# A change to a kernel

A Trainium2 kernel in raw Bass for eight cores. Each change is traced through the code before it is run; then its result is given, and at the end why.

## The inputs

The reference program's inputs, by name, type and shape, before any split over the cores:

~~~text
x: float32 [4, 512, 512]
ctx_2048: float32 [4, 512, 512]
L0_attn_Wq: float32 [512, 512]
L0_attn_bq: float32 [512]
L0_attn_Wk: float32 [512, 512]
L0_attn_bk: float32 [512]
L0_attn_Wv: float32 [512, 512]
L0_attn_bv: float32 [512]
L0_attn_Wo: float32 [512, 512]
L0_attn_bo: float32 [512]
L0_ffn_gate_w: float32 [2816, 512]
L0_ffn_down_w: float32 [512, 1408]
L0_ffn_gate_norm_w: float32 [512]
L0_ffn_down_norm_w: float32 [1408]
L1_attn_W_qkv: float32 [512, 6144]
L1_attn_conv_w: float32 [6144, 1, 4]
L1_attn_W_z: float32 [512, 2048]
L1_attn_W_b: float32 [512, 16]
L1_attn_W_a: float32 [512, 16]
L1_attn_dt_bias: float32 [16]
L1_attn_A_log: float32 [16]
L1_attn_norm_weight: float32 [128]
L1_attn_W_out: float32 [2048, 512]
L1_xattn_Wh: float32 [4, 128, 128]
L1_xattn_wg_w: float32 [512, 512]
L1_xattn_wo_w: float32 [512, 512]
L1_xattn_gn_gamma: float32 [512]
L1_xattn_gn_beta: float32 [512]
L1_ffn_Wc: float32 [1024, 512]
L1_ffn_temperature: float32 []
L1_ffn_genes: float32 [1024, 64]
L1_ffn_Wd: float32 [512, 64]
L1_ffn_Wu: float32 [512, 64]
L1_ffn_norm_w: float32 [512]
L1_ffn_scale: float32 []
~~~

## The kernel

This version passes the check below. Parts that the changes do not touch are left out, as marked.

~~~python
from contextlib import ExitStack
import numpy as np
import concourse.bass as bass
from concourse import mybir
F32 = mybir.dt.float32
BF16 = mybir.dt.bfloat16
ALU = mybir.AluOpType
ACT = mybir.ActivationFunctionType
AX = mybir.AxisListType
P = 128
CORES = 8
B, SEQ, D = 4, 512, 512
OWN = SEQ // CORES
OWN_TILES = B * OWN // P
# ... lines 15 to 23 left out
class Steps:
    def __init__(self, sem, names):
        self.sem, self.names, self.last = sem, list(names), -1
        assert len(set(self.names)) == len(self.names)
    def start(self):
        return self.sem, len(self.names)
    def step(self, name):
        self.last = (self.last + 1) % len(self.names)
        assert self.names[self.last] == name, (self.names[self.last], name)
        return self.sem, 1
    def now(self, i, name):
        return self.sem, max(i * len(self.names) + len(self.names) + self.names.index(name) + 1, 1)
    def before(self, i, name):
        return self.now(i - 1, name)
def each(name, n):
    return [f"{name}{i}" for i in range(n)]
def wide(ap, n):
    return ap.unsqueeze(2).to_broadcast([ap.shape[0], ap.shape[1], n])
# ... lines 42 to 44 left out
        def sb(name, shape, dt=F32):
            return ctx.enter_context(nc.sbuf_tensor("la_" + name, shape, dt))
# ... lines 47 to 50 left out
        x_t = [sb(f"x_t{d}", [P, KT, SEQ]) for d in range(2)]
# ... lines 52 to 58 left out
        def sem(name):
            return ctx.enter_context(nc.semaphore("la_" + name))
# ... lines 61 to 262 left out
        def sb(name, shape, dt=F32):
            return ctx.enter_context(nc.sbuf_tensor("xa_" + name, shape, dt))
# ... lines 265 to 272 left out
        def sem(name):
            return ctx.enter_context(nc.semaphore("xa_" + name))
# ... lines 275 to 278 left out
        pe_turn = Steps(sem("pe_turn"), [f"turn{j}{g}" for j, g in groups])
# ... lines 280 to 298 left out
        def has(t):
            return 0 <= t < TILES
# ... lines 301 to 323 left out
                pool.tensor_tensor(x_tok[:, t, :], x_tok[:, t, :], mixed[:, :], ALU.add).then_inc(*res_did.step("did"))
# ... lines 325 to 501 left out
                dve.tensor_tensor(mixed[:, :], mix_bank[:, :], spread[:, :], ALU.mult).then_inc(*mixed_did.step("did"))
# ... lines 503 to 581 left out
    S = 2
    with ExitStack() as ctx:
        def sb(name, shape, dt=F32):
            return ctx.enter_context(nc.sbuf_tensor("tf_" + name, shape, dt))
# ... lines 586 to 589 left out
        tanh = [sb(f"tanh{k}", [P, CHUNK]) for k in range(2)]
        h, square = [[sb(f"h{s}{d}", [P, INTER]) for s in range(S)] for d in range(2)], sb("square", [P, INTER])
# ... lines 592 to 604 left out
        def sem(name):
            return ctx.enter_context(nc.semaphore("tf_" + name))
        norms_in, ident_ready, std_did, rstd_did, shift_did = (sem(n) for n in ("norms_in", "ident_ready", "std_did", "rstd_did", "shift_did"))
        PAIRS = TILES // S
# ... lines 609 to 614 left out
        act_input, act_gate, act_output = (Steps(sem(n), names) for n, names in (
            ("act_input", both("round", "xq", "xq_t")), ("act_gate", parts("tanh")[0:5] + ["square0"] + parts("tanh")[5:] + both("square")[1:] + both("std")),
            ("act_output", ["round0", "round1", "hq0", "hq_t0", "hq1", "hq_t1"])))
        dve_input, dve_gate, dve_output = (Steps(sem(n), names) for n, names in (
            ("dve_input", [f"{n}{s}" for s in range(S) for n in ("xn", "max", "scale", "half")]),
            ("dve_gate", parts("gated", "h")),
            ("dve_output", [f"{n}{s}" for s in range(S) for n in ("max", "rms", "scale", "back")] + both("hq_t")
             + [f"{n}{s}" for s in range(S) for n in ("res", "stats", "moments", "kept")])))
        pool_input, pool_gate, pool_output = (Steps(sem(n), names) for n, names in (
            ("pool_input", both("clip")), ("pool_gate", both("hn")), ("pool_output", both("clip"))))
        block = ctx.enter_context(nc.Block())
        def has(i):
            return 0 <= i < PAIRS
# ... lines 628 to 777 left out
                def output(step, s):
                    if has(i):
                        step(i, s)
# ... lines 781 to 882 left out
                def output(step, s):
                    if has(i):
                        step(i, s)
# ... lines 886 to 911 left out
def delta_attention(nc, A, x_tok, x_own, squares, columns, psum, later):
    H, C, S, TAPS, HP = 16, TPB, 2, 4, P // 2
    PAIRS = H * B // S
    Q, K, V, Z = range(4)
    HALO = OWN + TAPS - 1
# ... lines 917 to 921 left out
    KEYS, TOKENS, VALUES, GRAMS, SCALES, HEADS = 5, 5, 4, 4, 8, 3
    SOLVED = 3
    with ExitStack() as outer:
        x_t = outer.enter_context(nc.sbuf_tensor("da_x_t", [P, KT, B, SEQ], F32))
        sum_q = outer.enter_context(nc.sbuf_tensor("da_sum_q", [P, OWN_TILES, H], F32))
        sum_o = outer.enter_context(nc.sbuf_tensor("da_sum_o", [P, OWN_TILES, H], F32))
        norm_col = outer.enter_context(nc.sbuf_tensor("da_norm_col", [P, 1], F32))
        w_out_in = outer.enter_context(nc.semaphore("da_w_out_in"))
        o_own = x_tok[:, 0:TILES // 2, :].rearrange("p t d -> p (t d)").rearrange("p (a h n) -> p a h n", a=OWN_TILES, h=H)
        n_both = [x_tok[:, TILES // 2 + d * S:TILES // 2 + (d + 1) * S, :].rearrange("p s (c n) -> p s c n", c=C) for d in range(GRAMS)]
        w_out = x_t[:, :, :, :].rearrange("p c b n -> p (c b) n")
        with ExitStack() as ctx:
            def sb(name, shape, dt=F32):
                return ctx.enter_context(nc.sbuf_tensor("da_" + name, shape, dt))
            def sem(name):
                return ctx.enter_context(nc.semaphore("da_" + name))
            def two(name, shape, dt=F32):
                return [sb(f"{name}{s}", shape, dt) for s in range(S)]
# ... lines 940 to 943 left out
            g_log, neg_decay, decay_end = (sb(n, [P, TILES, H]) for n in ("g_log", "neg_decay", "decay_end"))
            own_decay = sb("own_decay", [P, OWN_TILES, H])
# ... lines 946 to 950 left out
            sums, eps_sums, inv_sums = (sb(n, [P, S, C]) for n in ("sums", "eps_sums", "inv_sums"))
# ... lines 952 to 959 left out
            w_ba = v_tok[3][:, 0, 0, :].rearrange("p (c n) -> p c n", c=KT)
# ... lines 961 to 1003 stand in the diff
            blocks_in_did, inverses_out = sem("blocks_in_did"), sem("inverses_out")
            grams_out, u_in = ([sem(f"{n}{d}") for d in range(2)] for n in ("grams_out", "u_in"))
            block = ctx.enter_context(nc.Block())
            def blocks(ap):
                return ap.rearrange("p (c n) -> p c n", n=P)
# ... lines 1009 to 1011 left out
            def has(i):
                return 0 <= i < PAIRS
            def at(i, s):
                return i // 2, i % 2 * 2 + s
            def chunks_of(i, s, ap):
                h, b = at(i, s)
                return ap[:, b * C:(b + 1) * C, h]
# ... lines 1019 to 1021 left out
            def own_rows(s):
                return slice(s * OWN, (s + 1) * OWN)
            def keys(i, s, c):
                return k_feat[i % KEYS][:, s, c * P:(c + 1) * P]
# ... lines 1026 to 1032 left out
            def _(sp):
# ... lines 1034 to 1077 left out
                for h in range(2):
                    weights_of(h)
# ... lines 1080 to 1086 stand in the diff
                    if it % 2 == 1 and has(it - 3):
                        inverses_of(it // 2 - 1)
# ... lines 1089 to 1095 left out
                sp.wait_ge(*pe_project[1].now(PAIRS - 1, "v"))
                sp.wait_ge(*pe_query.now(H - 1, "z"))
# ... lines 1098 to 1104 stand in the diff
                    if n >= 8:
                        pe.wait_ge(*(dve_pre if n % 2 else act_pre).now(0, f"x_t{n - 8}"))
# ... lines 1107 to 1155 left out
                def turn_v(i, s):
                    pe.wait_ge(*dve_project[s].now(i, "silu_v"))
                    pe.wait_ge(*(act_turn[0].now(i, "v_tok") if s else dve_turn[1].now(i, "n_t")))
                    for c in range(C):
# ... lines 1160 to 1182 stand in the diff
                        pe.wait_ge(*dve_turned.now(i, "t"))
                        pe.wait_ge(*dve_invert[s].now(i - 1, "u_decay"))
# ... lines 1185 to 1191 left out
                def off_both(i, s, l):
# ... lines 1193 to 1200 left out
                    for left, right in pairs_of(l):
                        for c in range(C):
                            mm = pe.matmul(out[left, C * HP + c * z:C * HP + (c + 1) * z], y[s][right, c, :],
# ... lines 1204 to 1222 stand in the diff
                    pe.wait_ge(*act_scan[s].now(i, f"rest{c}"))
                    pe.matmul(first[s], k_tok[i % TOKENS][:, s, c, :], rest[s][:, :], start=True, stop=True) \
                        .then_inc(*pe_scan[s].step(f"grow{c}"))
                def recall(i, s, c):
# ... lines 1227 to 1244 stand in the diff
                    pe.wait_ge(*dve_project[0].now(2 * h + 1, "tap_v3"))
# ... lines 1246 to 1252 stand in the diff
                for it in range(PAIRS + SOLVED + 1):
                    a, n, r = it, it - SOLVED, it - SOLVED - 1
                    def products(s, which, *steps):
                        if has(a):
                            project(a, s, which, steps)
                    def scan(i, step, *args):
                        if has(i):
# ... lines 1260 to 1319 stand in the diff
                for n in range(0, TILES, 2):
                    act.wait_ge(*pe_pre.now(0, f"x_t{n}"))
# ... lines 1322 to 1353 left out
                def tanh(i, s, n, name):
                    act.wait_ge(*dve_project[s].now(i, f"tap_{name}3"))
                    act.wait_ge(*(dve_project[s].now(i, "silu_k") if n else dve_project[s].now(i - 1, "silu_v")))
                    act.activation(half_tanh[s][:, :], v_feat[s][:, :] if n else k_feat[i % KEYS][:, s, :], ACT.Tanh, scale=0.5) \
                        .then_inc(*act_project[s].step(f"tanh_{name}"))
                def turned_k(i, s):
# ... lines 1360 to 1365 stand in the diff
                    act.wait_ge(*act_root.now(i - 1, "root"))
                    for c in range(C):
# ... lines 1368 to 1376 left out
                def turned_v(i, s):
                    act.wait_ge(*pe_turn[s].now(i, "v"))
                    act.wait_ge(*dve_scan[s].now(i - VALUES, "rhs3"))
                    act.wait_ge(*act_root.now(i, "root"))
                    for c in range(C):
                        did = act.activation(v_tok[i % VALUES][:, s, c, :], turn_bank[:, c * P:(c + 1) * P], ACT.Copy,
# ... lines 1383 to 1391 stand in the diff
                    for left, right in pairs_of(l):
                        did = act.activation(y[right, :, :], invert_bank[s][right, 0:C * z].rearrange("p (c n) -> p c n", n=z),
                                             ACT.Copy, scale=-1.0)
                    did.then_inc(*act_invert[s].step(f"yt{l}"))
                def weighted(i, s, c):
# ... lines 1397 to 1400 left out
                    else:
                        act.activation(delta[s][:, :], second[s], ACT.Copy, scale=gain(i, s, c, 0)) \
# ... lines 1403 to 1434 stand in the diff
                for it in range(PAIRS + SOLVED + 1):
                    a, n, r = it, it - SOLVED, it - SOLVED - 1
                    def scan(i, step, *args):
                        if has(i):
                            for s in range(S):
# ... lines 1440 to 1490 stand in the diff
                pool.memset(t_[:, :, :, :], 0.0).then_inc(*pool_pre.step("zero_t"))
# ... lines 1492 to 1500 stand in the diff
                    pool.memset(blocks_inv[:, :, :], 0.0).then_inc(*pool_solve.step("clear"))
                    pool.wait_ge(*pool_solve.now(h, "clear"))
# ... lines 1503 to 1506 left out
                    for j in range(Z0 - 1, 0, -1):
# ... lines 1508 to 1513 left out
                            .then_inc(*pool_solve.step(f"outer{j}"))
                        pool.wait_ge(*pool_solve.now(h, f"outer{j}"))
# ... lines 1516 to 1523 stand in the diff
                for h in range(H):
# ... lines 1525 to 1530 left out
                for i in range(PAIRS - 3, PAIRS):
# ... lines 1532 to 1538 stand in the diff
                    dve.tensor_copy(x_t[:, n % KT, n // KT, :], psum[n % 8][:, :]).then_inc(*dve_pre.step(f"x_t{n}"))
# ... lines 1540 to 1574 left out
                def silu(i, s, n, name):
                    conv = v_feat[s] if n else k_feat[i % KEYS][:, s, :]
                    dve.wait_ge(*act_project[s].now(i, f"tanh_{name}"))
# ... lines 1578 to 1585 stand in the diff
                    dve.tensor_scalar(eps_sums[:, s, :], sums[:, s, :], 1e-6, None, ALU.add).then_inc(*dve_turn[s].step("eps"))
# ... lines 1587 to 1612 left out
                def double5(i, s):
# ... lines 1614 to 1616 left out
                    dve.tensor_copy(t_[right, s, :, left], new(s, right, C * z, z)).then_inc(*dve_invert[s].step("t5"))
                    for left, right in pairs_of(5):
                        did = dve.tensor_copy(inverse(i, s)[left, :, right], new(s, left, C * HP, z))
                    did.then_inc(*dve_invert[s].step("u5"))
# ... lines 1621 to 1627 stand in the diff
                    dve.wait_ge(*pe_invert[s].now(i, "uu6"))
                    left, right = pairs_of(6)[0]
                    dve.tensor_tensor(u[right, :, right], u[right, :, right], d_t[s][right, :, right], ALU.mult) \
# ... lines 1631 to 1645 stand in the diff
                    dve.wait_ge(*act_query.now(h, "tanh"))
                    dve.scalar_tensor_tensor(q_own[h % HEADS][:, :, :], q_own[h % HEADS][:, :, :], 1.0, conv_q[:, :, :],
                                             ALU.add, ALU.mult).then_inc(*dve_query.step("silu"))
# ... lines 1649 to 1655 stand in the diff
                    dve.wait_ge(*pe_scan[s].now(i, f"state_k{c}"))
                    dve.scalar_tensor_tensor(rhs[s][:, :], first[s], chunk_of(i, s, c, neg_decay), v_tok[i % VALUES][:, s, c, :],
                                             ALU.mult, ALU.add).then_inc(*dve_scan[s].step(f"rhs{c}"))
                def carry(i, s, c):
                    dve.wait_ge(*pe_scan[s].now(i, f"grow{c}"))
                    if c == 0:
                        dve.tensor_copy(state[s][:, :], first[s]).then_inc(*dve_scan[s].step("state0"))
# ... lines 1663 to 1673 stand in the diff
                    a, n, r = it, it - SOLVED, it - SOLVED - 1
                    def scan(i, step, *args):
                        if has(i):
# ... lines 1677 to 1721 stand in the diff
def delta_outputs(nc, A, x_own, gated, sum_o, sum_q, norm_col, w_out, w_out_in, squares, columns, psum, held):
    H, T = gated.shape[2], OWN_TILES
    with ExitStack() as ctx:
        def sb(name, shape, dt=F32):
            return ctx.enter_context(nc.sbuf_tensor("do_" + name, shape, dt))
        def sem(name):
            return ctx.enter_context(nc.semaphore("do_" + name))
# ... lines 1729 to 1808 left out
        def sb(name, shape):
            return ctx.enter_context(nc.sbuf_tensor("rt_" + name, shape, F32, side="right"))
# ... lines 1811 to 1816 left out
        def sem(name):
            return ctx.enter_context(nc.semaphore("rt_" + name))
# ... lines 1819 to 1835 left out
    H, T, S = D // P, OWN_TILES, B // OWN_TILES
# ... lines 1837 to 1839 left out
        def sb(name, shape, dt=F32):
            return ctx.enter_context(nc.sbuf_tensor("rt_" + name, shape, dt))
        def sem(name):
            return ctx.enter_context(nc.semaphore("rt_" + name))
        x_t, q_t, q_back = sb("x_t", [P, KT, T * P]), sb("q_t", [P, H, T * P]), sb("q_back", [P, H, T * P])
        attn, mixed_ctx = [sb(f"attn{d}", [P, TPB, OWN]) for d in range(2)], [sb(f"mixed_ctx{d}", [P, T * P]) for d in range(2)]
        gate, mixed, mixed_t, y, square = (sb(n, [P, T, D]) for n in ("gate", "mixed", "mixed_t", "y", "square"))
# ... lines 1847 to 1851 left out
        pe_score, pe_mix, pe_out = (Steps(sem(n), ["did"]) for n in ("pe_score", "pe_mix", "pe_out"))
# ... lines 1853 to 2027 left out
        def sb(name, shape):
            return ctx.enter_context(nc.sbuf_tensor("gt_" + name, shape, F32))
# ... lines 2030 to 2045 left out
    ROUNDS, S = 4, OWN_TILES
    MARK = -3.0e38
    with ExitStack() as ctx:
        def sb(name, shape, dt=F32):
            return ctx.enter_context(nc.sbuf_tensor("gf_" + name, shape, dt))
        def sem(name):
            return ctx.enter_context(nc.semaphore("gf_" + name))
        def two(name, shape):
            return [sb(f"{name}{s}", shape) for s in range(S)]
        w_c, genes, w_down, w_up, norm, scalars = (tables.w_c, tables.genes, tables.w_down, tables.w_up, tables.norm, tables.scalars)
        w_c_in, weights_in, genes_in = tables.w_c_in, tables.weights_in, tables.genes_in
        xn, x_t = two("xn", [P, D]), two("x_t", [P, KT, P])
# ... lines 2058 to 2233 left out
        def sb(name, shape, scope=ctx):
            return scope.enter_context(nc.sbuf_tensor(name, shape, F32))
# ... lines 2236 to 2271 left out
    decay = np.exp(-np.arange(SEQ, dtype=np.float32) / np.float32(SEQ)).astype(np.float32)[order]
# ... lines 2273 to 2335 left out
~~~

## The check

Each version is built for the chip and then run in the instruction-level simulator with its race detector on. The run must end, and the outputs must be finite and agree with the reference within bounds. A version can fail by a data race, a semaphore race, a deadlock, NaN or inf, wrong values, a read of memory that it has not written, or a refusal by the build. The simulator fills memory that was never written with NaN and refuses most reads of bytes that still belong to an earlier tile. The race detector takes semaphore waits and drains, with what follows from them, as order. Queue order serves between TensorE's matmuls and transposes, except in the row-tile case below; on another engine it does not order a compute instruction's write after an earlier compute instruction's read, whatever the distance. It also counts as data races, when nothing orders them, two engines on one PSUM bank and 32-partition quadrant, reads included; two matmuls from different row tiles of one tiling mode into one bank and quadrant; and two Pool instructions in which different Q7 cores both read or both write the same 16 partitions, the cores being counted from each operand's start partition. A wait on an engine's compute instruction covers its earlier compute instructions. Most reads of SBUF or PSUM bytes last written under another tensor's name are refused, padding included.

## Change 1, to the kernel above

~~~diff
--- before.py
+++ after.py
@@ -961,43 +961,51 @@
             ba_rows = v_tok[3][:, 1, :, :].rearrange("p c n -> p (c n)")
             blocks_in, blocks_inv = (sb(n, [BLOCKS, Z0, Z0]) for n in ("blocks_in", "blocks_inv"))
             outer_product = sb("outer_product", [BLOCKS, Z0 * Z0 // 4])
-            p_t = [[sb(f"p_t{s}{d}", [P, OWN]) for d in range(2)] for s in range(S)]
-            rest, delta, state, rhs, o_state = (two(n, [P, P]) for n in ("rest", "delta", "state", "rhs", "o_state"))
+            p_t = [sb(f"p_t{d}", [P, S, OWN]) for d in range(2)]
+            rest, delta, state, rhs = (two(n, [P, P]) for n in ("rest", "delta", "state", "rhs"))
+            o_state = sb("o_state", [P, P])
             conv_q, square_q = sb("conv_q", [P, B, OWN]), sb("square_q", [P, B, OWN])
             q_own = [sb(f"q_own{d}", [P, B, OWN]) for d in range(HEADS)]
             z_gate = [sb(f"z_gate{d}", [P, OWN_TILES, P]) for d in range(HEADS)]
             project_bank, turn_bank = psum[0:2], psum[2]
             invert_bank, scan_bank, side_bank = psum[3:5], psum[5:7], psum[7]
             first, second = ([bank[:, n * P:(n + 1) * P] for bank in scan_bank] for n in range(2))
+            within, recalled, scores = (side_bank[:, n * P:(n + 1) * P] for n in range(3))
+            norm_sums = side_bank[:, 3 * P:3 * P + OWN_TILES]
+            query_bank = project_bank[0]
             once_in, w_in = sem("once_in"), [sem(f"w_in{d}") for d in range(2)]
             pe_pre = Steps(sem("pe_pre"), each("x_t", TILES) + ["ba", "turn_ba", "sums"])
             act_pre = Steps(sem("act_pre"), ["ident_b", "notyet_b"] + each("x_t", TILES)[0::2] + ["neg_a", "ba_rows", "tanh", "abs", "exp", "log", "decay", "to_end", "end"])
             dve_pre = Steps(sem("dve_pre"), each("x_t", TILES)[1::2] + ["own", "neg_a", "g_in", "beta", "g_sum", "g_log", "neg_decay", "beta_rest"])
-            own_in, own_decay_in = sem("own_in"), sem("own_decay_in")
+            own_in = sem("own_in")
             def staged(engine, stage, names):
                 return [Steps(sem(f"{engine}_{stage}{s}"), names) for s in range(S)]
             pe_project, pe_turn = staged("pe", "project", ["k", "v"]), staged("pe", "turn", ["k", "gram", "v"])
             pe_invert = staged("pe", "invert", ["yt5", "uu5", "yt6", "uu6"])
-            pe_side = staged("pe", "side", ["decay", "qk"])
+            pe_side = Steps(sem("pe_side"), each("decay", S))
+            pe_scores = Steps(sem("pe_scores"), ["qk"])
             pe_scan = staged("pe", "scan", ["w0", "grow0", "state_k1", "w1", "grow1", "state_k2", "w2", "grow2",
-                                            "state_k3", "w3", "within", "state_q"])
-            pe_query = Steps(sem("pe_query"), ["q", "z"])
-            pe_norm_q, dve_norm_q = Steps(sem("pe_norm_q"), ["sums"]), Steps(sem("dve_norm_q"), ["sums"])
+                                            "state_k3", "w3"])
+            pe_out = Steps(sem("pe_out"), ["out"])
+            pe_query = Steps(sem("pe_query"), ["q", "z", "norms"])
             act_project = staged("act", "project", ["tap_k", "tanh_k", "tap_v", "tanh_v"])
             act_turn = staged("act", "turn", ["k_tok", "sums", "v_tok"])
             act_root = Steps(sem("act_root"), ["root"])
             act_invert = staged("act", "invert", ["yt5", "yt6"])
-            act_side = staged("act", "side", ["decay"])
-            act_scan = staged("act", "scan", ["rest0", "rest1", "rest2", "delta", "o_state"])
+            act_side = Steps(sem("act_side"), each("decay", S))
+            act_scan = staged("act", "scan", ["rest0", "rest1", "rest2", "delta"])
             act_query = Steps(sem("act_query"), ["tap", "tanh", "square", "tanh_z"])
-            act_output = Steps(sem("act_output"), ["square"])
+            act_output = Steps(sem("act_output"), ["o_state"])
+            act_squared = Steps(sem("act_squared"), ["square"])
             dve_project = staged("dve", "project", [f"tap_{n}{k}" if k else f"silu_{n}" for n in "kv" for k in (1, 2, 3, 0)])
             dve_turn = staged("dve", "turn", ["eps", "inv", "scales", "n_t"])
             dve_turned = Steps(sem("dve_turned"), ["t"])
-            dve_invert = staged("dve", "invert", ["t5", "u5", "u_left", "u_right", "u_decay", "p_t"])
-            dve_scan = staged("dve", "scan", ["state0", "rhs1", "state1", "rhs2", "state2", "rhs3", "o"])
-            dve_query = Steps(sem("dve_query"), ["tap1", "tap2", "tap3", "silu", "z_gate"])
-            pool_decay = staged("pool", "decay", ["gm"])
+            dve_invert = staged("dve", "invert", ["t5", "u5", "u_left", "u_right", "u_decay"])
+            dve_scores = Steps(sem("dve_scores"), ["p_t"])
+            dve_output = Steps(sem("dve_output"), ["o"])
+            dve_scan = staged("dve", "scan", ["state0", "rhs1", "state1", "rhs2", "state2", "rhs3"])
+            dve_query = Steps(sem("dve_query"), ["tap1", "tap2", "tap3", "silu", "z_gate", "norms"])
+            pool_decay = Steps(sem("pool_decay"), each("gm", S))
             pool_pre = Steps(sem("pool_pre"), ["zero0", "zero1", "zero_t"])
             pool_output = Steps(sem("pool_output"), ["gated"])
             pool_solve = Steps(sem("pool_solve"), ["clear", "eye"] + [f"{n}{j}" for j in range(Z0 - 1, 0, -1) for n in ("outer", "row")])
@@ -1080,7 +1088,7 @@
                 sp.wait_ge(*act_pre.now(0, "decay"))
                 for b in range(B):
                     sp.dma_start(own_decay[own_rows(b % S), b // S, :], decay[P - OWN:P, b * C + C - 1, :]) \
-                        .then_inc(own_decay_in, 16)
+                        .then_inc(own_in, 16)
                 for it in range(PAIRS + 2):
                     if it % 2 == 0 and 2 <= it // 2 + 1 < H:
                         weights_of(it // 2 + 1)
@@ -1098,7 +1106,7 @@
                 sp.dma_start(w_out, A["w_out"].rearrange("(h p) n -> p h n", p=P)).then_inc(w_out_in, 16)
             @block.tensor
             def _(pe):
-                for e in (pe_pre, *pe_project, *pe_turn, *pe_invert, *pe_side, *pe_scan, pe_query, pe_norm_q):
+                for e in (pe_pre, *pe_project, *pe_turn, *pe_invert, pe_side, pe_scores, *pe_scan, pe_out, pe_query):
                     pe.sem_inc(*e.start())
                 for n in range(TILES):
                     b, c = divmod(n, KT)
@@ -1160,23 +1168,24 @@
                         mm = pe.transpose(turn_bank[:, c * P:(c + 1) * P], v_feat[s][:, c * P:(c + 1) * P], ident)
                     mm.then_inc(*pe_turn[s].step("v"))
                 def norms(h):
-                    pe.wait_ge(*dve_invert[1].now(2 * h + 1 - SOLVED, "p_t"))
                     pe.wait_ge(*act_query.now(h, "square"))
                     for t in range(OWN_TILES):
-                        mm = pe.matmul(side_bank[:, t:t + 1], square_q[:, t * S:(t + 1) * S, :].rearrange("p b n -> p (b n)"),
+                        mm = pe.matmul(norm_sums[:, t:t + 1], square_q[:, t * S:(t + 1) * S, :].rearrange("p b n -> p (b n)"),
                                        squares[:, C_ONES, 0:1], start=True, stop=True)
-                    mm.then_inc(*pe_norm_q.step("sums"))
+                    mm.then_inc(*pe_query.step("norms"))
                 def decays(i, s):
-                    pe.wait_ge(*pool_decay[s].now(i, "gm"))
+                    pe.wait_ge(*pool_decay.now(i, f"gm{s}"))
                     if s:
-                        pe.wait_ge(*act_side[0].now(i, "decay"))
+                        pe.wait_ge(*act_side.now(i, "decay0"))
                     else:
-                        pe.wait_ge(*dve_invert[1].now(i - 1, "p_t"))
-                        pe.wait_ge(*dve_norm_q.now(min((i + SOLVED) // 2, H) - 1, "sums"))
+                        pe.wait_ge(*act_side.now(i - 1, "decay1"))
+                        pe.wait_ge(*dve_output.now(i - 2, "o"))
+                        pe.wait_ge(*dve_scores.now(i - 1, "p_t"))
+                        pe.wait_ge(*dve_query.now(min((i + SOLVED) // 2, H) - 1, "norms"))
                     pe.matmul(side_bank[:, :], squares[:, C_AFTER, :], gm[s][:, :, :].rearrange("p c n -> p (c n)"),
                               start=True, stop=False)
                     pe.matmul(side_bank[:, C * P - OWN:C * P], ident_b[:, :], notyet_b[:, P - OWN:P], start=False, stop=True) \
-                        .then_inc(*pe_side[s].step("decay"))
+                        .then_inc(*pe_side.step(f"decay{s}"))
                 def off_left(i, s, l):
                     out, z = invert_bank[s], 2 ** l
                     if l == 5:
@@ -1204,19 +1213,19 @@
                                            u[right, c, right], start=True, stop=True)
                     mm.then_inc(*pe_invert[s].step(f"uu{l}"))
                 def queries(i):
-                    pe.wait_ge(*act_side[1].now(i, "decay"))
+                    pe.wait_ge(*act_side.now(i, "decay1"))
                     pe.wait_ge(*dve_query.now(i // 2, "silu"))
                     for s in range(S):
                         h, b = at(i, s)
-                        pe.matmul(side_bank[:, s * OWN:(s + 1) * OWN], keys(i, s, C - 1), q_own[h % HEADS][:, b, :],
-                                  start=True, stop=True).then_inc(*pe_side[s].step("qk"))
+                        mm = pe.matmul(scores[:, own_rows(s)], keys(i, s, C - 1), q_own[h % HEADS][:, b, :], start=True, stop=True)
+                    mm.then_inc(*pe_scores.step("qk"))
                 def weigh(i, s, c):
                     if c:
                         pe.wait_ge(*dve_scan[s].now(i, f"rhs{c}"))
                     else:
                         pe.wait_ge(*dve_invert[s].now(i, "u_decay"))
                         pe.wait_ge(*act_turn[s].now(i, "v_tok"))
-                        pe.wait_ge(*dve_scan[s].now(i - 1, "o"))
+                        pe.wait_ge(*act_scan[s].now(i - 1, "delta"))
                     pe.matmul(second[s], inverse(i, s)[:, c, :], rhs[s][:, :] if c else v_tok[i % VALUES][:, s, 0, :],
                               start=True, stop=True).then_inc(*pe_scan[s].step(f"w{c}"))
                 def grow(i, s, c):
@@ -1227,18 +1236,20 @@
                     pe.wait_ge(*dve_scan[s].now(i, f"state{c - 1}"))
                     pe.matmul(first[s], keys(i, s, c), state[s][:, :], start=True, stop=True) \
                         .then_inc(*pe_scan[s].step(f"state_k{c}"))
-                def outputs(i, s):
-                    h, b = at(i, s)
-                    pe.wait_ge(*act_scan[s].now(i, "delta"))
-                    pe.wait_ge(*dve_invert[s].now(i, "p_t"))
-                    pe.matmul(first[s][own_rows(s), :], p_t[s][i % 2][:, :], delta[s][:, :], start=True, stop=True) \
-                        .then_inc(*pe_scan[s].step("within"))
-                    pe.matmul(second[s][own_rows(s), :], q_own[h % HEADS][:, b, :], state[s][:, :], start=True, stop=True) \
-                        .then_inc(*pe_scan[s].step("state_q"))
+                def outputs(i):
+                    pe.wait_ge(*act_side.now(i + 1, "decay1"))
+                    pe.wait_ge(*dve_scores.now(i, "p_t"))
+                    pe.wait_ge(*dve_output.now(i - 1, "o"))
+                    for s in range(S):
+                        h, b = at(i, s)
+                        pe.wait_ge(*act_scan[s].now(i, "delta"))
+                        pe.matmul(within[own_rows(s), :], p_t[i % 2][:, s, :], delta[s][:, :], start=True, stop=True)
+                        mm = pe.matmul(recalled[own_rows(s), :], q_own[h % HEADS][:, b, :], state[s][:, :], start=True, stop=True)
+                    mm.then_inc(*pe_out.step("out"))
                 def own_queries(h):
                     pe.wait_ge(*dve_project[0].now(2 * h, "tap_v3"))
                     for c in range(KT):
-                        mm = pe.matmul(project_bank[0][:, 0:B * HALO].rearrange("p (b n) -> p b n", b=B), weights[h % 2][:, c, Q, :],
+                        mm = pe.matmul(query_bank[:, 0:B * HALO].rearrange("p (b n) -> p b n", b=B), weights[h % 2][:, c, Q, :],
                                        x_t[:, c, :, SEQ - HALO:SEQ], start=c == 0, stop=c == KT - 1)
                     mm.then_inc(*pe_query.step("q"))
                 def own_gates(h):
@@ -1246,7 +1257,7 @@
                     for t in range(OWN_TILES):
                         for c in range(KT):
                             for k in range(S):
-                                mm = pe.matmul(project_bank[0][own_rows(k), t * P:(t + 1) * P], x_t[:, c, t * S + k, SEQ - OWN:SEQ],
+                                mm = pe.matmul(query_bank[own_rows(k), t * P:(t + 1) * P], x_t[:, c, t * S + k, SEQ - OWN:SEQ],
                                                weights[h % 2][:, c, Z, :], start=c == 0, stop=c == KT - 1)
                     mm.then_inc(*pe_query.step("z"))
                 gates_and_decays()
@@ -1260,60 +1271,62 @@
                             for s in range(S):
                                 step(i, s, *args)
                     if it == SOLVED:
-                        pe.wait_ge(own_decay_in, 16 * B)
+                        pe.wait_ge(own_in, 32 * B)
+                    products(0, 0, 0, 1)
                     scan(r, weigh, 0)
-                    products(0, 0, 0, 1)
-                    if has(a - 1):
-                        turn_v(a - 1, 1)
+                    products(0, 0, 2, 3)
                     scan(r, grow, 0)
-                    products(0, 0, 2, 3)
                     if it == 0:
                         decay_sums()
                         pe.wait_ge(*act_pre.now(0, "end"))
+                    products(1, 0, 0, 1)
                     scan(r, recall, 1)
-                    products(1, 0, 0, 1)
+                    products(1, 0, 2, 3)
                     scan(r, weigh, 1)
-                    products(1, 0, 2, 3)
+                    if has(a - 1):
+                        turn_v(a - 1, 1)
+                    if has(n):
+                        decays(n, 0)
                     scan(r, grow, 1)
                     if has(a):
                         turn_k(a, 0)
+                    products(0, 1, 0, 1)
                     scan(r, recall, 2)
-                    products(0, 1, 0, 1)
-                    if has(n):
-                        decays(n, 0)
                     if has(a):
                         gram(a, 0)
+                    scan(n, off_left, 5)
                     scan(r, weigh, 2)
-                    scan(n, off_left, 5)
                     products(0, 1, 2, 3)
                     scan(r, grow, 2)
+                    scan(n, off_both, 5)
                     if has(a):
                         turn_k(a, 1)
-                    scan(n, off_both, 5)
+                    scan(r, recall, 3)
                     if has(n):
                         decays(n, 1)
                     products(1, 1, 0, 1)
-                    scan(r, recall, 3)
+                    scan(r, weigh, 3)
                     if has(a):
                         gram(a, 1)
                     scan(n, off_left, 6)
-                    scan(r, weigh, 3)
-                    products(1, 1, 2, 3)
-                    scan(n, off_both, 6)
                     if has(a):
-                        turn_v(a, 0)
                         if a % 2 == 0:
                             own_queries(a // 2)
                         else:
                             own_gates(a // 2)
-                    scan(r, outputs)
+                    scan(n, off_both, 6)
+                    products(1, 1, 2, 3)
+                    if has(r):
+                        outputs(r)
+                    if has(a) and a % 2 == 1:
+                        norms(a // 2)
                     if has(n):
                         queries(n)
-                    if has(a) and a % 2 == 1:
-                        norms(a // 2)
+                    if has(a):
+                        turn_v(a, 0)
             @block.scalar
             def _(act):
-                for e in (act_pre, *act_project, *act_turn, act_root, *act_invert, *act_side, *act_scan, act_query, act_output):
+                for e in (act_pre, *act_project, *act_turn, act_root, *act_invert, act_side, *act_scan, act_query, act_output, act_squared):
                     act.sem_inc(*e.start())
                 act.activation(ident_b[:, :], squares[:, C_IDENT, :], ACT.Copy).then_inc(*act_pre.step("ident_b"))
                 act.activation(notyet_b[:, :], squares[:, C_NOTYET, :], ACT.Copy).then_inc(*act_pre.step("notyet_b"))
@@ -1360,6 +1373,7 @@
                     act.wait_ge(*pe_turn[s].now(i, "k"))
                     act.wait_ge(*pe_scan[s].now(i - TOKENS, "grow2"))
                     act.activation(k_tok[i % TOKENS][:, s, :, :], blocks(turn_bank[:, :]), ACT.Copy).then_inc(*act_turn[s].step("k_tok"))
+                def key_sums(i, s):
                     act.wait_ge(*act_turn[s].now(i, "k_tok"))
                     act.wait_ge(*(act_turn[0].now(i, "sums") if s else act_turn[1].now(i - 1, "sums")))
                     act.wait_ge(*dve_turn[s].now(i - 1, "eps"))
@@ -1383,9 +1397,9 @@
                                              scale=root[i % 2][:, s, c:c + 1])
                     did.then_inc(*act_turn[s].step("v_tok"))
                 def expo(i, s):
-                    act.wait_ge(*pe_side[s].now(i, "decay"))
-                    act.wait_ge(*dve_invert[s].now(i - 1, "p_t"))
-                    act.activation(d_t[s][:, :, :], blocks(side_bank[:, :]), ACT.Exp).then_inc(*act_side[s].step("decay"))
+                    act.wait_ge(*pe_side.now(i, f"decay{s}"))
+                    act.wait_ge(*dve_scores.now(i - 1, "p_t"))
+                    act.activation(d_t[s][:, :, :], blocks(side_bank[:, :]), ACT.Exp).then_inc(*act_side.step(f"decay{s}"))
                 def off_left(i, s, l):
                     act.wait_ge(*pe_invert[s].now(i, f"yt{l}"))
                     z, y = 2 ** l, (y32 if l == 5 else y64)[s]
@@ -1403,32 +1417,33 @@
                             .then_inc(*act_scan[s].step("delta"))
                 def tap_q(h):
                     act.wait_ge(*pe_query.now(h, "q"))
-                    act.activation(conv_q[:, :, :], project_bank[0][:, 0:B * HALO].rearrange("p (b n) -> p b n", b=B)[:, :, 3:HALO],
+                    act.activation(conv_q[:, :, :], query_bank[:, 0:B * HALO].rearrange("p (b n) -> p b n", b=B)[:, :, 3:HALO],
                                    ACT.Copy, scale=taps[:, h, Q * TAPS + 3:Q * TAPS + 4]).then_inc(*act_query.step("tap"))
                 def query_ends(h):
                     act.wait_ge(*dve_query.now(h, "tap3"))
-                    act.wait_ge(*pe_scan[1].now(2 * (h - HEADS) + 1, "state_q"))
+                    act.wait_ge(*pe_out.now(2 * (h - HEADS) + 1, "out"))
                     act.activation(q_own[h % HEADS][:, :, :], conv_q[:, :, :], ACT.Tanh, scale=0.5).then_inc(*act_query.step("tanh"))
                 def query_squares(h):
                     act.wait_ge(*dve_query.now(h, "silu"))
-                    act.wait_ge(*pe_norm_q.now(h - 1, "sums"))
+                    act.wait_ge(*pe_query.now(h - 1, "norms"))
                     act.activation(square_q[:, :, :], q_own[h % HEADS][:, :, :], ACT.Square).then_inc(*act_query.step("square"))
                 def tanh_z(h):
                     act.wait_ge(*pe_query.now(h, "z"))
                     act.wait_ge(*pool_output.now(2 * (h - HEADS) + 1, "gated"))
-                    act.activation(z_gate[h % HEADS][:, :, :], project_bank[0][:, 0:OWN_TILES * P].rearrange("p (t n) -> p t n", t=OWN_TILES),
+                    act.activation(z_gate[h % HEADS][:, :, :], query_bank[:, 0:OWN_TILES * P].rearrange("p (t n) -> p t n", t=OWN_TILES),
                                    ACT.Tanh, scale=0.5).then_inc(*act_query.step("tanh_z"))
-                def from_state(i, s):
-                    h, b = at(i, s)
-                    act.wait_ge(*pe_scan[s].now(i, "state_q"))
-                    act.wait_ge(*dve_scan[s].now(i - 1, "o"))
-                    act.activation(o_state[s][own_rows(s), :], second[s][own_rows(s), :], ACT.Copy,
-                                   scale=own_decay[own_rows(s), b // S, h:h + 1]).then_inc(*act_scan[s].step("o_state"))
+                def from_state(i):
+                    h, b = at(i, 0)
+                    act.wait_ge(*pe_out.now(i, "out"))
+                    act.wait_ge(*pe_scores.now(min(i + 1, PAIRS - 1), "qk"))
+                    act.wait_ge(*dve_output.now(i - 1, "o"))
+                    act.activation(o_state[:, :], recalled, ACT.Copy, scale=own_decay[:, b // S, h:h + 1]) \
+                        .then_inc(*act_output.step("o_state"))
                 def squared_output(i):
                     act.wait_ge(*pool_output.now(i, "gated"))
-                    act.wait_ge(*act_output.now(i - 1, "square"))
+                    act.wait_ge(*act_squared.now(i - 1, "square"))
                     act.activation(squared_o[:, :], o_own[:, i % 2, i // 2, :], ACT.Square,
-                                   accum_out=sum_o[:, i % 2, i // 2:i // 2 + 1]).then_inc(*act_output.step("square"))
+                                   accum_out=sum_o[:, i % 2, i // 2:i // 2 + 1]).then_inc(*act_squared.step("square"))
                 act.wait_ge(own_in, 16 * B)
                 gates_and_decays()
                 decay_sums()
@@ -1440,51 +1455,56 @@
                                 step(i, s, *args)
                     if it == SOLVED:
                         act.wait_ge(*dve_pre.now(0, "beta_rest"))
-                        act.wait_ge(own_decay_in, 16 * B)
+                        act.wait_ge(own_in, 32 * B)
                     scan(r, weighted, 0)
+                    if has(a):
+                        tap(a, 0, 0, "k")
+                        tanh(a, 0, 0, "k")
+                        tap(a, 1, 0, "k")
+                    scan(r, weighted, 1)
                     if has(a - 1):
                         turned_v(a - 1, 1)
                     if has(a):
-                        tap(a, 0, 0, "k")
-                        tanh(a, 0, 0, "k")
-                    scan(r, weighted, 1)
-                    if has(a):
-                        tap(a, 1, 0, "k")
                         turned_k(a, 0)
                         tanh(a, 1, 0, "k")
+                        key_sums(a, 0)
+                    scan(r, weighted, 2)
+                    scan(n, off_left, 5)
                     if has(n):
                         expo(n, 0)
-                    scan(r, weighted, 2)
-                    scan(n, off_left, 5)
                     if has(a):
                         tap(a, 0, 1, "v")
                         turned_k(a, 1)
-                        tanh(a, 0, 1, "v")
+                        key_sums(a, 1)
                     if has(n):
                         expo(n, 1)
+                    scan(r, weighted, 3)
                     if has(a):
+                        tanh(a, 0, 1, "v")
                         roots(a)
                     scan(n, off_left, 6)
-                    scan(r, weighted, 3)
                     if has(a):
-                        tap(a, 1, 1, "v")
-                        turned_v(a, 0)
                         if a % 2 == 0:
                             tap_q(a // 2)
                         else:
                             tanh_z(a // 2)
+                        tap(a, 1, 1, "v")
+                        if a % 2 == 0:
+                            query_ends(a // 2)
+                    if has(r):
+                        from_state(r)
+                    if has(a):
                         tanh(a, 1, 1, "v")
-                    scan(r, from_state)
-                    if has(a) and a % 2 == 0:
-                        query_ends(a // 2)
-                        query_squares(a // 2)
+                        turned_v(a, 0)
+                        if a % 2 == 0:
+                            query_squares(a // 2)
                     if has(r - 2):
                         squared_output(r - 2)
                 squared_output(PAIRS - 2)
                 squared_output(PAIRS - 1)
             @block.gpsimd
             def _(pool):
-                for e in (pool_pre, pool_solve, pool_output, *pool_decay):
+                for e in (pool_pre, pool_solve, pool_output, pool_decay):
                     pool.sem_inc(*e.start())
                 for d in range(2):
                     pool.memset(u_both[d][:, :, :, :], 0.0).then_inc(*pool_pre.step(f"zero{d}"))
@@ -1492,9 +1512,9 @@
                 pool.wait_ge(*dve_pre.now(0, "g_log"))
                 def decays(i):
                     for s in range(S):
-                        pool.wait_ge(*pe_side[s].now(i - 1, "decay"))
+                        pool.wait_ge(*pe_side.now(i - 1, f"decay{s}"))
                         pool.tensor_tensor(gm[s][:, :, :], squares[:, C_UPTO, :].unsqueeze(1).to_broadcast([P, C, P]),
-                                           wide(chunks_of(i, s, g_log), P), ALU.mult).then_inc(*pool_decay[s].step("gm"))
+                                           wide(chunks_of(i, s, g_log), P), ALU.mult).then_inc(*pool_decay.step(f"gm{s}"))
                 def solve(h):
                     if h:
                         pool.wait_ge(inverses_out, 16 * h)
@@ -1516,8 +1536,7 @@
                         pool.tensor_tensor(blocks_inv[:, 0:j, j:Z0], blocks_inv[:, 0:j, j:Z0], product, ALU.subtract) \
                             .then_inc(*pool_solve.step(f"row{j}"))
                 def gated_output(i):
-                    for s in range(S):
-                        pool.wait_ge(*dve_scan[s].now(i, "o"))
+                    pool.wait_ge(*dve_output.now(i, "o"))
                     pool.wait_ge(*dve_query.now(i // 2, "z_gate"))
                     o, z = o_own[:, i % 2, i // 2, :], z_gate[i // 2 % HEADS][:, i % 2, :]
                     pool.tensor_tensor(o, o, z, ALU.mult).then_inc(*pool_output.step("gated"))
@@ -1532,7 +1551,7 @@
                     gated_output(i)
             @block.vector
             def _(dve):
-                for e in (dve_pre, *dve_project, *dve_turn, dve_turned, *dve_invert, *dve_scan, dve_query, dve_norm_q):
+                for e in (dve_pre, *dve_project, *dve_turn, dve_turned, *dve_invert, dve_scores, *dve_scan, dve_output, dve_query):
                     dve.sem_inc(*e.start())
                 for n in range(1, TILES, 2):
                     dve.wait_ge(*pe_pre.now(0, f"x_t{n}"))
@@ -1578,8 +1597,8 @@
                     dve.scalar_tensor_tensor(conv[:, :], half_tanh[s][:, :], 1.0, conv[:, :], ALU.add, ALU.mult) \
                         .then_inc(*dve_project[s].step(f"silu_{name}"))
                 def query_norms(h):
-                    dve.wait_ge(*pe_norm_q.now(h, "sums"))
-                    dve.tensor_copy(sum_q[:, :, h], side_bank[:, 0:OWN_TILES]).then_inc(*dve_norm_q.step("sums"))
+                    dve.wait_ge(*pe_query.now(h, "norms"))
+                    dve.tensor_copy(sum_q[:, :, h], norm_sums).then_inc(*dve_query.step("norms"))
                 def scaled_gram(i, s):
                     h, b = at(i, s)
                     dve.wait_ge(*act_turn[s].now(i, "sums"))
@@ -1621,7 +1640,7 @@
                 def decayed_left(i, s):
                     u = inverse(i, s)
                     dve.wait_ge(*dve_invert[s].now(i, "u5"))
-                    dve.wait_ge(*act_side[s].now(i, "decay"))
+                    dve.wait_ge(*act_side.now(i, f"decay{s}"))
                     dve.tensor_tensor(u[:, :, 0:HP], u[:, :, 0:HP], d_t[s][:, :, 0:HP], ALU.mult).then_inc(*dve_invert[s].step("u_left"))
                 def double6(i, s):
                     u = inverse(i, s)
@@ -1631,15 +1650,18 @@
                         .then_inc(*dve_invert[s].step("u_right"))
                     dve.tensor_tensor(u[left, :, right], new(s, left, C * HP, HP), d_t[s][left, :, right], ALU.mult) \
                         .then_inc(*dve_invert[s].step("u_decay"))
-                def end_invert(i, s):
-                    dve.wait_ge(*pe_side[1].now(i, "qk"))
-                    dve.wait_ge(*pe_scan[s].now(i - 2, "within"))
-                    dve.tensor_tensor(p_t[s][i % 2][:, :], side_bank[:, s * OWN:(s + 1) * OWN], d_t[s][:, C - 1, P - OWN:P], ALU.mult) \
-                        .then_inc(*dve_invert[s].step("p_t"))
+                def end_invert(i):
+                    dve.wait_ge(*pe_scores.now(i, "qk"))
+                    dve.wait_ge(*pe_out.now(i - 2, "out"))
+                    dve.wait_ge(*act_output.now(i - 1, "o_state"))
+                    dve.wait_ge(*act_side.now(i, "decay1"))
+                    for s in range(S):
+                        did = dve.tensor_tensor(p_t[i % 2][:, s, :], scores[:, own_rows(s)], d_t[s][:, C - 1, P - OWN:P], ALU.mult)
+                    did.then_inc(*dve_scores.step("p_t"))
                 def taps_q(h):
                     for k in (1, 2, 3):
                         dve.wait_ge(*(act_query.now(h, "tap") if k == 1 else dve_query.now(h, f"tap{k - 1}")))
-                        dve.scalar_tensor_tensor(conv_q[:, :, :], project_bank[0][:, 0:B * HALO].rearrange("p (b n) -> p b n", b=B)
+                        dve.scalar_tensor_tensor(conv_q[:, :, :], query_bank[:, 0:B * HALO].rearrange("p (b n) -> p b n", b=B)
                                                  [:, :, 3 - k:HALO - k], taps[:, h, Q * TAPS + 3 - k:Q * TAPS + 4 - k],
                                                  conv_q[:, :, :], ALU.mult, ALU.add).then_inc(*dve_query.step(f"tap{k}"))
                 def silu_q(h):
@@ -1649,7 +1671,7 @@
                 def gates(h):
                     z = z_gate[h % HEADS]
                     dve.wait_ge(*act_query.now(h, "tanh_z"))
-                    dve.scalar_tensor_tensor(z[:, :, :], z[:, :, :], 1.0, project_bank[0][:, 0:OWN_TILES * P]
+                    dve.scalar_tensor_tensor(z[:, :, :], z[:, :, :], 1.0, query_bank[:, 0:OWN_TILES * P]
                                              .rearrange("p (t n) -> p t n", t=OWN_TILES), ALU.add, ALU.mult) \
                         .then_inc(*dve_query.step("z_gate"))
                 def remain(i, s, c):
@@ -1663,11 +1685,9 @@
                     else:
                         dve.scalar_tensor_tensor(state[s][:, :], state[s][:, :], chunk_of(i, s, c, decay_end), first[s],
                                                  ALU.mult, ALU.add).then_inc(*dve_scan[s].step(f"state{c}"))
-                def output(i, s):
-                    h, b = at(i, s)
-                    dve.wait_ge(*act_scan[s].now(i, "o_state"))
-                    dve.tensor_tensor(o_own[own_rows(s), b // S, h, :], first[s][own_rows(s), :], o_state[s][own_rows(s), :],
-                                      ALU.add).then_inc(*dve_scan[s].step("o"))
+                def output(i):
+                    dve.wait_ge(*act_output.now(i, "o_state"))
+                    dve.tensor_tensor(o_own[:, i % 2, i // 2, :], within, o_state[:, :], ALU.add).then_inc(*dve_output.step("o"))
                 gates_and_decays()
                 decay_sums()
                 for it in range(PAIRS + SOLVED + 1):
@@ -1677,45 +1697,44 @@
                             for s in range(S):
                                 step(i, s, *args)
                     scan(r, carry, 0)
+                    if has(a):
+                        conv_taps(a, 0, 0, "k")
                     scan(r, remain, 1)
                     if has(a):
-                        conv_taps(a, 0, 0, "k")
                         silu(a, 0, 0, "k")
+                        conv_taps(a, 1, 0, "k")
                     scan(r, carry, 1)
-                    if has(a):
-                        conv_taps(a, 1, 0, "k")
-                    scan(r, remain, 2)
                     if has(n):
                         turned_inverse(n)
+                    scan(r, remain, 2)
                     if has(a):
                         silu(a, 1, 0, "k")
                         scaled_gram(a, 0)
                     scan(r, carry, 2)
-                    if has(a):
-                        conv_taps(a, 0, 1, "v")
                     scan(n, double5)
                     scan(r, remain, 3)
                     if has(a):
+                        conv_taps(a, 0, 1, "v")
+                    scan(n, decayed_left)
+                    if has(a):
                         scaled_gram(a, 1)
                         silu(a, 0, 1, "v")
-                    scan(n, decayed_left)
-                    if has(a):
-                        conv_taps(a, 1, 1, "v")
-                    scan(n, double6)
-                    if has(a):
                         if a % 2 == 0:
                             taps_q(a // 2)
                         else:
                             gates(a // 2)
-                    scan(r, output)
+                    scan(n, double6)
                     if has(a):
-                        silu(a, 1, 1, "v")
-                    scan(n, end_invert)
-                    if has(a):
+                        conv_taps(a, 1, 1, "v")
                         if a % 2 == 0:
                             silu_q(a // 2)
-                        else:
-                            query_norms(a // 2)
+                        silu(a, 1, 1, "v")
+                    if has(r):
+                        output(r)
+                    if has(n):
+                        end_invert(n)
+                    if has(a) and a % 2 == 1:
+                        query_norms(a // 2)
         held = RetentionTables(nc, later, A)
         delta_outputs(nc, A, x_own, o_own, sum_o, sum_q, norm_col, w_out, w_out_in, squares, columns, psum, held)
     return held
~~~

### Trace

1. The hunks, in order.
- Allocation: `p_t` becomes two `[P, S, OWN]` tensors, and `o_state` becomes one `[P, P]`. psum[7] is cut into `within` (columns 0-127), `recalled` (128-255), `scores` (256-383) and `norm_sums` (384-385). `query_bank` is psum[0].
- Semaphores: `own_decay_in` folds into `own_in`. `pe_side`, `act_side` and `pool_decay` become one each with a step per s. `pe_scores`, `pe_out`, `dve_scores`, `dve_output` and `act_squared` are new.
- PE: `norms`, `decays`, `queries`, `weigh`, `outputs` and the loop order.
- ACT: `key_sums` is split from `turned_k`; `expo`, `query_ends`, `query_squares`, `from_state` and the loop order.
- Pool: `decays` and `gated_output` waits.
- DVE: `query_norms`, `decayed_left`, `end_invert`, `output` and the loop order.

2. Constants. PAIRS = 16*4//2 = 32 and SOLVED = 3, so `range(PAIRS + SOLVED + 1)` runs it = 0..35. At each trip a = it, n = it-3, r = it-4, hence n = r+1. `has` admits 0..31.

3. Do the `Steps` orders still match their lists?
- `pe_query`: q on an even trip, z then norms on the odd one, as listed.
- `act_query`: tap, tanh, square on an even trip, then tanh_z.
- `dve_query`: tap1-3 and silu, then z_gate and norms.
- `act_turn[0]`: `turned_k`, `key_sums`, `turned_v` in one trip. `act_turn[1]`: v_tok of a-1 comes before k_tok of a.
- `pe_scan[s]`: w0, grow0, state_k1, ..., w3. `dve_invert[s]`: t5, u5, u_left, u_right, u_decay.
The assert in `step` therefore passes.

4. `own_in`. ACT waits for 16*B = 64 before its gates. The decay DMAs are issued after sp waits on `act_pre` "decay", which ACT issues after passing that wait. They bring the count to 128, and PE and ACT wait `32 * B` = 128 at it = 3. ACT's early wait cannot be met by the later increments. Any other wait on `own_in` is in lines left out.

5. Side bank, decays. `decays(n, 0)` overwrites all 512 columns. It waits for `act_side` decay1 of n-1, `dve_output` o of n-2, `dve_scores` p_t of n-1, and norms. At it = 10, n = 7: the last outputs were of r = 5 = n-2, and the last scores were of 6 = n-1. The norms index is min(10//2, 16)-1 = 4, issued at it = 9. `recalled` of 5 was read by ACT before `o_state`, on which DVE's `output(5)` waited. All four regions are released, and by these same waits PE does not meet another reader of the bank.

6. Side bank, second half of a trip. `outputs(r)` waits for decay1 of r+1 = n, p_t of r, and o of r-1; `norms` and `queries(n)` follow. ACT's `from_state(r)` waits for qk of n, so PE's writes to the bank in that trip have finished. DVE's `output(r)` waits for `o_state`, and `end_invert(n)` waits for o_state of n-1 = r. `query_norms` comes last on DVE. PE, ACT and DVE thus take turns.

7. Does `norms` at it = 3, where `outputs` is skipped since r = -1, meet ACT's `expo(0, 1)`? PE issues `off_both(0, s, 6)` first. It reads `y`, which ACT writes in `off_left(.., 6)` after `expo(n, 1)`. The wait itself stands in lines left out; a wait on that yt6 would cover expo as well. No finding can rest on it.

8. Buffers of the scan. `state[s]` is read by `outputs(r)`, and `carry(r+1, s, 0)` overwrites it after a grow0 that PE issues later. `delta[s]` is rewritten for i+1 by ACT only after a w3 that follows `outputs(i)` on PE, and matmuls complete in program order, as the Trainium skill's tensor engine page states. `second[s]` is now released by delta of i-1, its only remaining reader. `p_t[i % 2]` is rewritten after `pe_out` of i-2. `o_state` is rewritten after o of i-1. The full 128 rows of `within` and `recalled` are written by the two s halves (rows 0-63 and 64-127) before they are read.

9. Operand legality. `output` takes `within` (PSUM) and `o_state` (SBUF), so only one PSUM tensor input. `end_invert` takes `scores` (PSUM) and `d_t` (SBUF). Pool's operands are in SBUF. The matmul outputs start at partitions 0 and 64. The scale `own_decay[:, b // S, h:h + 1]` uses b = i%2*2, giving i%2, which is the right tile for both halves.

10. Loop order, middle trip. `outputs` needs delta, which ACT issues in `weighted` 3 before any wait on this trip's outputs. `from_state` needs qk(n), which needs silu of n//2 from an earlier trip and decay1(n), issued before. `tap(a, 1, 1, "v")` needs the last v product, which PE issues before `outputs`. `own_queries` needs tap_v3 of s=0: DVE reaches it after `remain` 3, fed by `recall` 3, already issued. No cycle appears in a middle trip.

11. The last trips, run by hand. At it = 34: r = 30, n = 31. `outputs(30)` waits `act_side.now(31, "decay1")`. `now` gives 31*2 + 2 + 1 + 1 = 66.
What raises `act_side`? `pe.sem_inc`-style start on ACT gives 2, and `expo` gives one per call, under `if has(n)`, for n = 0..31 and s = 0, 1: 64 more. The final value is 66. The wait at it = 34 is met exactly.

12. At it = 35: r = 31, n = 32. `if has(r): outputs(r)` holds, and the first line is `pe.wait_ge(*act_side.now(i + 1, "decay1"))` with i + 1 = 32. `now` gives 32*2 + 2 + 1 + 1 = 68. `has(32)` is false, so neither `decays` nor `expo` runs. The value stays at 66, two short.
Does something clamp the index? `from_state` writes `min(i + 1, PAIRS - 1)` for its qk wait; `outputs` has no such `min`, and `Steps.now` clamps only from below with `max(..., 1)`. Nothing later on ACT increments `act_side`.

13. Consequence. PE stops before the last two pairs of output matmuls, so `pe_out` of 31 never comes. ACT stops in `from_state(31)`, DVE in `output(31)` and Pool in `gated_output(31)`. The block never ends.

14. Weighing. The unreachable wait of 68 is reached on every schedule, provided nothing fails earlier. The side bank's sharing, the riskiest place for a race, is closed by the waits in steps 5 and 6, with the hidden yt6 wait of step 7 the only residue. The forecast is a hang at it = 35.

Verdict before the run: it deadlocks (chance of passing: 2 in 100).

### Result

The version deadlocked.

~~~text
DeadlockException: Deadlock detected!
simulate(): machine quiescent with 5 timeline(s) still parked — deadlock:
  Core 0: PE is stuck at I-13980 (EventSemaphore, just after kernel.py:1229): da_act_side (Sem189) is 66 and must be >= 68. Everything found on this core that adds to it has run; ACT I-17469 (Activation, kernel.py:1402) is the last in program order.
  Core 0: SP is stuck at I-23735 (EventSemaphore, just before kernel.py:1842): barrier_Pool_Activation_PE_DVE_SP_release (Sem97) is 0 and must be >= 1. PL I-23738 (EventSemaphore) would add 4, but comes 6 instructions after I-19808, where PL is stuck; 3 more instructions would add to it.
  Core 0: PL is stuck at I-19808 (EventSemaphore, just before kernel.py:1542): da_dve_output (Sem203) is 32 and must be >= 33. DVE I-23722 (TensorTensor, kernel.py:1690) would add 1, but comes 1 instruction after I-23721, where DVE is stuck.
  Core 0: ACT is stuck at I-17501 (EventSemaphore, just before kernel.py:1440): da_pe_out (Sem180) is 32 and must be >= 33. PE I-13988 (Matmult, kernel.py:1247) would add 1, but comes 8 instructions after I-13980, where PE is stuck.
  Core 0: DVE is stuck at I-23721 (EventSemaphore, just before kernel.py:1690): da_act_output (Sem193) is 32 and must be >= 33. ACT I-17504 (Activation, kernel.py:1440) would add 1, but comes 3 instructions after I-17501, where ACT is stuck.
~~~

## Trying a fix

Step 12 found this fault: `outputs(31)` waits for `act_side.now(32, "decay1")`, the 68 on which PE is stuck while `da_act_side` is 66. The repair tried caps the index at the last pair, as `from_state` does; the other printed forward index is already capped.

~~~diff
--- before.py
+++ after.py
@@ -1238,5 +1238,5 @@
                         .then_inc(*pe_scan[s].step(f"state_k{c}"))
                 def outputs(i):
-                    pe.wait_ge(*act_side.now(i + 1, "decay1"))
+                    pe.wait_ge(*act_side.now(min(i + 1, PAIRS - 1), "decay1"))
                     pe.wait_ge(*dve_scores.now(i, "p_t"))
                     pe.wait_ge(*dve_output.now(i - 1, "o"))
~~~

At it = 35 the wait becomes 66, which `expo(31, 1)` has supplied; earlier trips keep their counts. No decay of a pair 32 exists to protect, and p_t of 31 and o of 30 still guard the bank, so `pe_out` of 31 arrives and frees ACT, DVE and Pool. The residue is a race or wrong value that the hang hid, likely only around left-out waits on the turn bank, the query bank or yt6. Chance of passing: 86 in 100.

The patched version passed the check.

The block now ends and the check finds no race or wrong value; the patched version was not run on a chip. The patch cures the fault: for i up to 30 the target is unchanged, and for 31 it is the last count that `expo` supplies. It takes back no part of the change. The printed code holds two other forward indices, not one: `from_state` has `min(i + 1, PAIRS - 1)`, and `decays` on PE has `min((i + SOLVED) // 2, H) - 1`; both are capped. The forecast's doubt about the turn bank, the query bank and yt6 rested on left-out lines; no hunk was tested alone.

## Why change 1 failed

The rule comes from the code: `Steps.now` clamps only from below, by `max(..., 1)`, so an index past the last pair yields a target that no step supplies. Before the change, `outputs(i, s)` waited only on steps of its own pair i, which all exist.

A chip would be harmed too (not run): the code's wait can never be satisfied, and the Trainium skill's page on debugging hangs lists an unsatisfiable semaphore wait as a kernel-level cause of a hang.

The trace in hindsight. The forecast of the trace was right. Steps 11 and 12 decided it, and step 13's chain matches the parked engines. Step 7 left a doubt on a yt6 wait in left-out lines, and step 4 left other waits on `own_in` open; the patched version keeps both places unchanged, so the check accepts them, though that settles nothing about a chip. Step 12's contrast with the clamp in `from_state` is exactly the form of the repair.

To carry over. When a pipelined loop waits on the next item's step, compute the wait's target for the last item and compare it with the total that the guarded producer can ever add.
